# A change to a kernel

A Trainium2 kernel in raw Bass. Each change is traced through the code before it is run; then its result is given, and at the end why.

## The inputs

From the reference program:

~~~python
kernel_name = 'mk_xattn_ffn_d1_seqx_r8_4ef74f'
~~~

The reference program's inputs, by name, type and shape:

~~~text
x: float32 [32, 128, 128]
ctx_1024: float32 [32, 128, 128]
mask_BxS2_bf1: bool [32, 128]
L0_xattn_Wq: float32 [128, 128]
L0_xattn_Wkv: float32 [256, 128]
L0_xattn_Wc: float32 [128, 128]
L0_ffn_router_w: float32 [8, 128]
L0_ffn_w1: float32 [8, 512, 128]
L0_ffn_b1: float32 [8, 512]
L0_ffn_w2: float32 [8, 128, 512]
L0_ffn_b2: float32 [8, 128]
~~~

## The kernel

This version passes the check below. Parts that the changes do not touch are left out, as marked.

~~~python
from contextlib import ExitStack
import concourse.bass as bass
from concourse import mybir
F32 = mybir.dt.float32
BF16 = mybir.dt.bfloat16
U8 = mybir.dt.uint8
I32 = mybir.dt.int32
U32 = mybir.dt.uint32
ALU = mybir.AluOpType
ACT = mybir.ActivationFunctionType
AX = mybir.AxisListType
P = 128
BATCH, SEQ, D = 32, 128, 128
HEADS = 16
HD = D // HEADS
PAIRS = HEADS // 2
GB = 4
GROUPS = BATCH // GB
GT = GB * SEQ
EPS = 1e-5
EXPERTS, FF = 8, 512
FC = FF // P
# ... lines 23 to 26 left out
ROWS = SIDE_ROW + 6
# ... lines 28 to 30 left out
UW = 4 * SEQ
GAP_STEP = 9
PICKED_STEP = 14
ROUTER_STEPS = 40
DUMMY_STEP = 7
PADS_STEP = 10
TABLE_STEPS = 31
CREDIT = 1
RING = 3
LOOPED = 6
SHIFT_COLS = 6
TOKENS = BATCH * SEQ
TOPK = 2
REGION = TOKENS + P
ROW = D + 2
TILES = TOKENS * TOPK // P + EXPERTS - 1
# ... lines 47 to 53 stand in the diff
    import numpy as np
    rest, parts = np.float32(value), []
    for _ in range(3):
        bits = np.array(rest, np.float32).view(np.uint32)
        top = np.array((int(bits) & 0xFFFF0000), np.uint32).view(np.float32)
        parts.append(float(top))
        rest = np.float32(rest - top)
    return parts
def xattn_ffn(nc, x, ctx_t, mask, mask_t, wq_t, wkv_t, wc_t, router_t, w1_t, b1, w2_t, b2, out):
    stack = ExitStack()
    with stack:
        def sb(name, shape, dt=F32):
            return stack.enter_context(nc.sbuf_tensor(name, shape, dt))
        def ps(name, shape, dt=F32):
            return stack.enter_context(nc.psum_tensor(name, shape, dt))
        def sem(name):
            return stack.enter_context(nc.semaphore(name))
# ... lines 71 to 79 left out
        ident = sb("ident", [P, P])
# ... lines 81 to 97 left out
        stacks = sb("stacks", [P, 3 * RING * PAIRS * GT // 2])
        QW, KW = PAIRS * GT, PAIRS * GT // 2
        LAST = (GROUPS - 1) % RING
        others = [i for i in range(RING) if i != LAST]
        q_at = {i: n * QW for n, i in enumerate(others)}
        k_at = {i: len(others) * QW + n * KW for n, i in enumerate(others)}
        q_at[LAST], k_at[LAST] = len(others) * (QW + KW), RING * QW + len(others) * KW
        qstack = [stacks[:, q_at[i]:q_at[i] + QW].bitcast(BF16).rearrange("p (i h t) -> p i h t", i=PAIRS, h=2)
                  for i in range(RING)]
        kstack = [stacks[:, k_at[i]:k_at[i] + KW].bitcast(BF16).rearrange("p (i t) -> p i t", i=PAIRS) for i in range(RING)]
        negmax = sb("negmax", [P, PAIRS, 2])
        shift = [sb(f"shift{i}", [P, SHIFT_COLS, HEADS], BF16) for i in range(2)]
        shift_rest = sb("shift_rest", [P, HEADS])
        shift_t = [sb(f"shift_t{i}", [3 * HEADS, SEQ], BF16) for i in range(2)]
        probs = [sb(f"probs{i}", [P, HEADS * SEQ]) for i in range(2)]
        key_terms, query_terms = (t[0:GROUPS, 0:3 * GT].bitcast(BF16).rearrange("g (s t) -> g s t", s=6) for t in probs)
        values = [sb(f"values{i}", [P, GB, HEADS, HEADROOM]) for i in range(RING)]
        denom = sb("denom", [P, HEADS])
        attn_t = sb("attn_t", [P, HEADS // 4, SEQ])
        y = sb("y", [P, HEADS, HD])
        y_t = sb("y_t", [P, SEQ])
# ... lines 119 to 124 stand in the diff
        first_row_i = sb("first_row_i", [P, EXPERTS], I32)
        lane_i = sb("lane_i", [P, 1], I32)
        tile_lim_i = sb("tile_lim_i", [1, TOKENS // P], I32)
        tile_no_i = sb("tile_no_i", [1, TABLE], I32)
        before = sb("before", [P, P], BF16)
        ones_b = sb("ones_b", [P, P], BF16)
        def carve(region):
            at = [0]
            def take(words):
                at[0] += words
                assert at[0] <= region.shape[1], (at[0], region.shape)
# ... lines 136 to 142 stand in the diff
        found = [rows_all[:, k * BATCH * D:(k + 1) * BATCH * D].rearrange("p (b d) -> p b d", b=BATCH)
                 for k in range(TOPK)]
        by_batch = [take(BATCH * EXPERTS).rearrange("p (b e) -> p b e", b=BATCH) for _ in range(7)]
        logits, masked, tmp8, totals_a, totals_b, *chosen = by_batch
        picked = take(BATCH * EXPERTS // 2).bitcast(BF16).rearrange("p (b e) -> p b e", b=BATCH)
        top = [take(BATCH) for _ in range(2)]
        index, gap, ratio = (take(BATCH) for _ in range(3))
        share = [take(BATCH) for _ in range(2)]
        row_f = take(TOPK * BATCH)
        row_i = take(TOPK * BATCH).bitcast(U32).rearrange("p (k b) -> p k b", k=TOPK)
        xg = [take(ROW) for _ in range(TRING)]
        take = carve(values[2][:].rearrange("p b h c -> p (b h c)"))
        iota8, first_row, last_row, row_pad = (take(EXPERTS) for _ in range(4))
        pad_at = take(EXPERTS).bitcast(U32)
        lane = take(1)
        pad_row = take(ROW)
        y_out = [take(D) for _ in range(TRING)]
# ... lines 160 to 163 left out
        expert_of, start_of = (lone(TABLE).bitcast(I32) for _ in range(2))
# ... lines 165 to 171 left out
        xg_t = [flat[i][:, 0:P] for i in range(2)]
        biased = [flat[i][:, P:P + FF] for i in range(2)]
        hidden = [flat[i][:, P + FF:P + 2 * FF] for i in range(2)]
        y_sum = [flat[i][:, P + 2 * FF:2 * P + 2 * FF] for i in range(2)]
        smax = [ps(f"smax{i}", [P, 2, 2, SEQ]) for i in range(2)]
        sexp = [ps(f"sexp{i}", [P, 4, 2, SEQ]) for i in range(2)]
# ... lines 178 to 185 left out
        dispatch_d = nc.dram_tensor("dispatch_d", [EXPERTS * REGION + P, ROW], F32, kind="Internal").ap()
# ... lines 187 to 229 left out
        y_ready = sem("y_ready")
        yt_done = sem("yt_done")
        yt_copied = sem("yt_copied")
        proj_done = sem("proj_done")
        resid_done = sem("resid_done")
        out_stored = sem("out_stored")
        router_steps = sem("router_steps")
        ratio_done = sem("ratio_done")
        logits_done = sem("logits_done")
        rows_normed = sem("rows_normed")
        rows_copied = sem("rows_copied")
        rows_sent = sem("rows_sent")
        ranks_done = sem("ranks_done")
        pads_sent = sem("pads_sent")
        wait_taken = sem("wait_taken")
        idle_rows_stored = sem("idle_rows_stored")
        table_steps = sem("table_steps")
        bias_loaded = sem("bias_loaded")
        xg_loaded = [sem(f"xg_loaded{i}") for i in range(TRING)]
        xg_turned = sem("xg_turned")
# ... lines 250 to 256 stand in the diff
        y_gated = sem("y_gated")
        y_sent = [sem(f"y_sent{i}") for i in range(TRING)]
        found_loaded = [sem(f"found_loaded{i}") for i in range(GROUPS)]
        found_added = sem("found_added")
        ffn_loaded = sem("ffn_loaded")
        assert EXPERTS == GROUPS
        STACK_DMAS = len(K_PARTS) + 2 * len(Q_PARTS) + 2
        neg = bf16_parts(-1e9)
        def stacks_ready(eng, g, gp):
            eng.wait_ge(stacks_loaded[gp], 16 * STACK_DMAS * ((g - gp) // RING + 1))
# ... lines 267 to 273 stand in the diff
        count_ps = smax[0][:].rearrange("p i h q -> p (i h q)")[:, BATCH * EXPERTS:2 * BATCH * EXPERTS]
        normed_ps = [prep[:], up_ps[1]]
        logits_ps = up_ps[0][:, 0:BATCH * EXPERTS]
        TURNED = {1: (0,), 2: (1, 2), 3: (3, 4)}
        LATE = (5, 6, 7)
        EARLY = BATCH - GB
        LN_PARTS = ((0, 2 * GB), (2 * GB, BATCH), (0, EARLY), (EARLY, BATCH))
        APPLIED = {1: range(0, 9), 2: range(9, 18), 3: range(18, EARLY)}
        def ring_count(t, r):
            return 16 * ((t - r) // TRING + 1)
        block = stack.enter_context(nc.Block())
        @block.sync
        def _(sp):
            sp.dma_start(mask_rows8[:], mask).then_inc(masks_loaded, 16)
            sp.dma_start(mask_cols8[:], mask_t).then_inc(masks_loaded, 16)
            sp.dma_start(xs[:, 0:2 * GB, :], x[:, 0:2 * GB, :]).then_inc(x_loaded, 16)
# ... lines 290 to 292 left out
            sp.dma_start(router_sb[:], router_t).then_inc(ffn_loaded, 16)
# ... lines 294 to 298 left out
            def load_ctx(g, gp):
                sp.dma_start(ctx_sb[gp][:], ctx_t[:, bass.ds(g * GT, GT)]).then_inc(ctx_loaded[gp], 16)
                sp.dma_start(kmask[gp][:], mask_d[bass.ds(g, 1), :].to_broadcast([P, GT])).then_inc(ctx_loaded[gp], 16)
            def stack_part(gp, part, step, g):
                sp.wait_ge(k_split if step == "k" else q_split, 4 * g + (1, 3, 4)[part])
                for slot in range(len(K_PARTS)):
                    if step == "k" and K_PARTS[slot] == part:
                        sp.dma_start(kstack[gp][SLOT * slot:SLOT * (slot + 1)], kpart[part][:]).then_inc(stacks_loaded[gp], 16)
                    if step == "q" and Q_PARTS[slot] == part:
                        for hp in range(2):
                            row = SLOT * slot + HD * hp
                            sp.dma_start(qstack[gp][row:row + HD, :, hp, :],
                                         qpart[part][HALF * hp:HALF * (hp + 1), :]).then_inc(stacks_loaded[gp], 16)
            def load_terms(g, gp):
                for tile, terms, copies in ((kstack[gp], key_terms_d, PAIRS), (qstack[gp], query_terms_d, HEADS)):
                    src = terms[bass.ds(g, 1), :, :].rearrange("g s t -> (g s) t").rearrange("s (o t) -> s o t", o=1)
                    sp.dma_start(tile[SIDE_ROW:ROWS], src.to_broadcast([6, copies, GT])).then_inc(stacks_loaded[gp], 16)
            def load_shift(n, g, gp, b):
                sp.wait_ge(shift_copied, n + 1)
                rows = qstack[gp][SHIFT_ROW:ROWS].rearrange("s i h t -> s (i h) t")
                sp.dma_start(rows[:, :, b * SEQ:(b + 1) * SEQ], shift_t[b % 2][:]).then_inc(shift_loaded[b % 2], 16)
# ... lines 320 to 325 stand in the diff
                for side in "kq":
                    for part in range(3):
                        stack_part(g, part, side, g)
            sp.wait_ge(cleared, RING)
            for b in range(GB - 1):
                load_shift(b, 0, 0, b)
            def group(g, gp, next_group, second_next):
                ahead, two_ahead = (gp + 1) % RING, (gp + 2) % RING
                for weights, src in ((w1_sb, w1_t), (w2_sb, w2_t)):
                    sp.dma_start(weights[:, bass.ds(g, 1)], src[:, bass.ds(g, 1)]).then_inc(ffn_loaded, 16)
                if second_next:
                    load_ctx(g + 2, two_ahead)
                    sp.wait_ge(sexp_done, 8 * g + 2)
                    load_terms(g + 2, two_ahead)
                load_shift(GB * g + 3, g, gp, 3)
                if second_next:
                    for part in range(3):
                        stack_part(two_ahead, part, "k", g + 2)
                if next_group:
                    load_shift(GB * g + 4, g + 1, ahead, 0)
                if second_next:
                    stack_part(two_ahead, 0, "q", g + 2)
                if next_group:
                    load_shift(GB * g + 5, g + 1, ahead, 1)
                if second_next:
                    for part in (1, 2):
                        stack_part(two_ahead, part, "q", g + 2)
                if next_group:
                    load_shift(GB * g + 6, g + 1, ahead, 2)
            with sp.Fori(0, LOOPED // RING) as it:
                for gp in range(RING):
                    group(RING * it + gp, gp, True, True)
# ... lines 358 to 364 stand in the diff
            sp.wait_ge(rows_sent, 16 * TOPK * BATCH)
            sp.wait_ge(pads_sent, 16 * EXPERTS)
            sp.wait_ge(idle_rows_stored, 16)
            sp.wait_ge(table_steps, TABLE_STEPS)
# ... lines 369 to 381 stand in the diff
            for g in range(GROUPS):
                part = slice(GB * g, GB * (g + 1))
                for k in range(TOPK):
                    sp.dma_start(found[k][:, part, :], found_d[k, :, part, :]).then_inc(found_loaded[g], 16)
            for g in range(GROUPS):
                part = slice(GB * g, GB * (g + 1))
                sp.wait_ge(found_added, 2 * (g + 1))
                sp.dma_start(out[:, part, :], xs[:, part, :]).then_inc(out_stored, 16)
            sp.wait_ge(out_stored, 16 * GROUPS)
        @block.gpsimd
        def _(pool):
            nc.gpsimd.memset(ident[:], 0.0).then_inc(ident_zero, 1)
            nc.gpsimd.memset(ident_b[:], 0.0).then_inc(ident_zero, 1)
            pool.wait_ge(ident_zero, 2)
            for m in (ident, ident_b):
                nc.gpsimd.affine_select(out=m[:], in_=m[:], compare_op=ALU.not_equal, fill=1.0, base=0,
# ... lines 398 to 400 left out
            nc.gpsimd.iota(first_row_i[:], [[REGION, EXPERTS]], base=0, channel_multiplier=0).then_inc(ident_made, 1)
# ... lines 402 to 414 left out
            no_shift = zero[:].to_broadcast([P, GT])
            def split(g, src, parts, rest, src_ready, step):
                pool.wait_ge(src_ready, g + 1)
                nc.gpsimd.tensor_tensor(parts[0][:], src[:], no_shift, ALU.add).then_inc(step, 1)
                pool.wait_ge(step, 4 * g + 1)
                nc.gpsimd.tensor_tensor(rest[:], src[:], parts[0][:], ALU.subtract).then_inc(step, 1)
                pool.wait_ge(step, 4 * g + 2)
                nc.gpsimd.tensor_tensor(parts[1][:], rest[:], no_shift, ALU.add).then_inc(step, 1)
# ... lines 423 to 429 left out
            def invert_root(part):
                first, end = LN_PARTS[part]
                pool.wait_ge(ln_var, part + 1)
                nc.gpsimd.tensor_tensor(rstd[:, first:end], var_eps[:, first:end],
                                        minus_half[:, 0:1].to_broadcast([P, end - first]), ALU.pow).then_inc(ln_rstd, 1)
# ... lines 435 to 438 left out
            with pool.Fori(0, LOOPED // RING) as it:
                for gp in range(RING):
                    splits(RING * it + gp + 2, (gp + 2) % RING, True)
# ... lines 442 to 445 left out
            for b in range(BATCH):
                for k in range(TOPK):
                    nc.gpsimd.indirect_dma_start(
                        out=dispatch_d, out_offset=bass.IndirectOffsetOnAxis(ap=row_i[:, k, b:b + 1], axis=0),
                        in_=rows_out[:, b, k, :], in_offset=None).then_inc(rows_sent, 16)
            pool.wait_ge(table_steps, PADS_STEP)
            for e in range(EXPERTS):
                nc.gpsimd.indirect_dma_start(
                    out=dispatch_d, out_offset=bass.IndirectOffsetOnAxis(ap=pad_at[:, e:e + 1], axis=0),
                    in_=pad_row, in_offset=None).then_inc(pads_sent, 16)
            def store_tile(t, r, first=False):
                if not first:
                    pool.wait_ge(wait_taken, t)
                pool.wait_ge(y_gated, t + 1)
                nc.gpsimd.tensor_tensor(wait_taker[:], zero[:], zero[:], ALU.add).then_inc(wait_taken, 1)
                nc.gpsimd.indirect_dma_start(
# ... lines 462 to 473 stand in the diff
                act.wait_ge(xqt_done, g + 1)
                if not first:
                    act.wait_ge(q_done, g)
                nc.scalar.activation(xq_t[:], prep[:], ACT.Copy).then_inc(xqt_copied, 1)
            def copy_q(g, first=False):
                act.wait_ge(q_done, g + 1)
                if not first:
                    act.wait_ge(q_split, 4 * g)
                nc.scalar.activation(q32[:], prep[:], ACT.Copy).then_inc(q_copied, 1)
            def copy_v(g, gp, first=False):
                act.wait_ge(v_done, g + 1)
                if not first:
                    act.wait_ge(attn_done, 4 * (g - 1))
                nc.scalar.activation(values[gp][:, :, :, 0:HD],
                                     prep[:].rearrange("p (b h d) -> p b h d", b=GB, d=HD),
                                     ACT.Copy).then_inc(v_copied, 1)
            def copy_shift(n, b, first=False):
                act.wait_ge(shift_turned, n + 1)
                if not first:
# ... lines 493 to 498 left out
            def exp(n, np_, u, free):
# ... lines 500 to 503 left out
                nc.scalar.activation(probs[np_][:, u * w:(u + 1) * w],
                                     sexp[u][:].rearrange("p i h q -> p (i h q)"), ACT.Exp).then_inc(exp_done, 1)
# ... lines 506 to 540 left out
                        copy_q(g + 2)
                    if b == 2 and next_group:
                        copy_v(g + 1, (gp + 1) % RING)
                    for turned in TURNED.get(b, ()) if not next_group else ():
                        copy_normed(turned)
            with act.Fori(0, LOOPED // RING) as it:
                for gp in range(RING):
                    group(RING * it + gp, gp, True, True)
            group(GROUPS - 2, 0, True, False)
            group(GROUPS - 1, 1, False, False)
            copy_yt(BATCH)
            for g in LATE:
                copy_normed(g)
            act.wait_ge(router_steps, GAP_STEP)
            nc.scalar.activation(ratio, gap, ACT.Exp).then_inc(ratio_done, 1)
            def copy_xg(t, i):
# ... lines 557 to 579 stand in the diff
            def turn_xq(g):
                pe.wait_ge(xq_ready, GB * (g + 1))
                for b in range(GB):
                    last = nc.tensor.transpose(prep[:, b * SEQ:(b + 1) * SEQ], xq[:, b, :], ident[:])
                last.then_inc(xqt_done, 1)
            def project_q(g):
                pe.wait_ge(xqt_copied, g + 1)
                nc.tensor.matmul(prep[:], wq_sb[:], xq_t[:], start=True, stop=True).then_inc(q_done, 1)
            def project_k(g, gp):
                ctx_ready(pe, g, gp)
                nc.tensor.matmul(prep[:], wkv_sb[:, 0:D], ctx_sb[gp][:], start=True, stop=True).then_inc(k_done, 1)
            def project_v(g, gp):
                for b in range(GB):
                    last = nc.tensor.matmul(prep[:, b * D:(b + 1) * D], ctx_sb[gp][:, b * SEQ:(b + 1) * SEQ],
                                            wkv_sb[:, D:2 * D], start=True, stop=True)
                last.then_inc(v_done, 1)
# ... lines 596 to 599 left out
            def scores_for_max(g, gp, j, free):
# ... lines 601 to 604 left out
                for i in range(2):
                    for hp in range(2):
                        last = nc.tensor.matmul(smax[j % 2][:, i, hp, :], qstack[gp][0:ROWS, 2 * u + i, hp, ks],
                                                kstack[gp][0:ROWS, 2 * u + i, ks], start=True, stop=True)
                last.then_inc(smax_done, 1)
            def scores_for_exp(n, b, gp, u, free):
# ... lines 611 to 613 left out
                for i in range(4):
                    last = nc.tensor.matmul(sexp[u][:, i, :, :], kstack[gp][0:ROWS, 4 * u + i, ks],
                                            qstack[gp][0:ROWS, 4 * u + i, :, ks], start=True, stop=True)
                last.then_inc(sexp_done, 1)
            def attend(n, b, gp):
                pe.wait_ge(exp_done, 2 * n + 2)
                pe.wait_ge(y_ready, n + 1)
                for h in range(HEADS):
                    rows = slice(HEADROOM * (h % 4), HEADROOM * (h % 4 + 1))
                    last = nc.tensor.matmul(attn_ps[rows, h // 4, :], values[gp][:, b, h, :],
                                            probs[b % 2][:, h * SEQ:(h + 1) * SEQ], start=True, stop=True)
                last.then_inc(attn_done, 1)
            def turn_heads(n):
                pe.wait_ge(attn_copied, n + 1)
                for c in range(HEADS // 4):
                    last = nc.tensor.transpose(tail[:, c * P:(c + 1) * P], attn_t[:, c, :], ident[:])
                last.then_inc(heads_done, 1)
            def turn_y(n):
                pe.wait_ge(y_ready, n + 1)
                nc.tensor.transpose(prep[:, 0:SEQ], y[:].rearrange("p h d -> p (h d)"), ident[:]).then_inc(yt_done, 1)
# ... lines 634 to 636 left out
            def project_router(g):
                pe.wait_ge(xqt_copied, GROUPS + g + 1)
                for b in range(GB):
                    n = GB * g + b
                    last = nc.tensor.matmul(logits_ps[:, n * EXPERTS:(n + 1) * EXPERTS], normed_t[g % 2][:, b * SEQ:(b + 1) * SEQ],
                                            router_sb[:], start=True, stop=True)
                last.then_inc(logits_done, 1)
            def turn_rows(g, finished):
# ... lines 645 to 649 left out
                for b in range(GB):
                    last = nc.tensor.transpose(normed_ps[g % 2][:, b * SEQ:(b + 1) * SEQ], rows_out[:, GB * g + b, 0, 0:D],
                                               ident[:])
                last.then_inc(xqt_done, 1)
# ... lines 654 to 678 left out
            def group(g, gp, next_group, second_next):
                ahead, two_ahead = (gp + 1) % RING, (gp + 2) % RING
                for b in range(GB):
# ... lines 682 to 710 left out
                        pe.wait_ge(resid_done, n + 1)
                        turn_shift(n + 3, (b + 3) % GB)
                    if more:
                        scores_for_exp(n + 1, nb, ngp, 1, True)
                    if next_group:
                        scores_for_max(g + 1, ahead, UNITS * b + 2, True)
                    if b < 2 and second_next or b == 2 and next_group:
                        pe.wait_ge(shift_copied, n + 4)
                    if b == 0 and second_next:
                        project_k(g + 2, two_ahead)
                    if b == 1 and second_next:
                        turn_xq(g + 2)
                    if b == 2 and next_group:
                        project_v(g + 1, ahead)
                    if next_group:
                        scores_for_max(g + 1, ahead, UNITS * b + 3, True)
                    if b == 1 and second_next:
                        project_q(g + 2)
                    if b == 1 and not next_group:
                        pe.wait_ge(ffn_loaded, 16 * (1 + 2 * EXPERTS))
                    for turned in TURNED.get(b, ()) if not next_group else ():
                        turn_rows(turned, n)
            with pe.Fori(0, LOOPED // RING) as it:
                for gp in range(RING):
                    group(RING * it + gp, gp, True, True)
            group(GROUPS - 2, 0, True, False)
            group(GROUPS - 1, 1, False, False)
            pe.wait_ge(xqt_copied, GROUPS + LATE[0])
            turn_y(BATCH)
            project_y(BATCH)
            for g in LATE:
                turn_rows(g, BATCH)
            project_router(GROUPS - 1)
            pe.wait_ge(router_steps, PICKED_STEP)
            all_picked = picked.rearrange("p b e -> p (b e)")
            nc.tensor.matmul(before_ps, before[:], all_picked, start=True, stop=True)
            nc.tensor.matmul(count_ps, ones_b[:], all_picked, start=True, stop=True).then_inc(ranks_done, 1)
            def turn_tile(t, i, r, first=False):
                pe.wait_ge(xg_loaded[r], ring_count(t, r))
                if not first:
                    pe.wait_ge(xg_copied, t)
# ... lines 752 to 791 stand in the diff
            def step(ins):
                steps[0] += 1
                ins.then_inc(mask_prep, 1)
            nc.vector.memset(y[:], 0.0).then_inc(y_ready, 1)
            nc.vector.memset(xs_all[:, 0, :], 0.0).then_inc(shift_cleared, 1)
            dve.wait_ge(masks_loaded, 32)
            step(nc.vector.tensor_copy(mask_rows[:], mask_rows8[:]))
            step(nc.vector.tensor_scalar(mask_cols[:], mask_cols8[:], float(HD) ** -0.5, None, ALU.mult))
            step(nc.vector.memset(key_terms[:, 3:6, :], 1.0))
            step(nc.vector.memset(query_terms[:, 3:6, :], 0.0))
            dve.wait_ge(mask_prep, 4)
            for i in range(2):
                nc.vector.memset(shift[i][:], 0.0).then_inc(shift_cleared, 1)
            for s in range(3):
                step(nc.vector.tensor_scalar(key_terms[:, s, :], mask_rows[:], -neg[s], neg[s], ALU.mult, ALU.add))
                step(nc.vector.tensor_copy(query_terms[:, s, :], mask_rows[:]))
            def clear_stack(i):
                nc.vector.memset(stacks[:, q_at[i]:q_at[i] + QW].bitcast(U32), 0).then_inc(cleared, 1)
# ... lines 810 to 812 left out
            def row_moments(part):
                at = slice(*LN_PARTS[part])
                dve.wait_ge(ln_stats, BATCH * (part // 2) + at.stop)
                nc.vector.tensor_tensor(mean_sum[:, at], stats[:, at, 1], stats[:, at, 4], ALU.add).then_inc(ln_moments, 1)
                nc.vector.tensor_tensor(mean_diff[:, at], stats[:, at, 1], stats[:, at, 4], ALU.subtract).then_inc(ln_moments, 1)
                nc.vector.tensor_tensor(moment_sum[:, at], stats[:, at, 2], stats[:, at, 5], ALU.add).then_inc(ln_moments, 1)
                dve.wait_ge(ln_moments, 6 * part + 3)
                nc.vector.tensor_scalar(mean[:, at], mean_sum[:, at], 0.5, None, ALU.mult).then_inc(ln_moments, 1)
                nc.vector.scalar_tensor_tensor(out=diff_sq[:, at], in0=mean_diff[:, at], scalar=0.25, in1=mean_diff[:, at],
                                               op0=ALU.mult, op1=ALU.mult).then_inc(ln_moments, 1)
                nc.vector.tensor_scalar(moment_sum[:, at], moment_sum[:, at], 1.0 / D, EPS,
                                        ALU.mult, ALU.add).then_inc(ln_moments, 1)
                dve.wait_ge(ln_moments, 6 * part + 6)
                nc.vector.tensor_tensor(var_eps[:, at], moment_sum[:, at], diff_sq[:, at], ALU.add).then_inc(ln_var, 1)
            def scale_queries(part):
                at = slice(*LN_PARTS[part])
                dve.wait_ge(ln_rstd, part + 1)
                nc.vector.tensor_tensor(qscale[:, at], rstd[:, at], mask_cols[:, at], ALU.mult).then_inc(ln_scale, 1)
                dve.wait_ge(ln_scale, part + 1)
            def layernorm_apply(g, first=False):
                if not first:
                    dve.wait_ge(xqt_done, g)
                for b in range(GB):
                    n = GB * g + b
                    one = slice(n, n + 1) if isinstance(n, int) else bass.ds(n, 1)
                    nc.vector.tensor_scalar(xq[:, b, :], xs[:, n, :], mean[:, one], qscale[:, one],
                                            ALU.subtract, ALU.mult).then_inc(xq_ready, 1)
            def mask_k(g, gp, first=False):
                dve.wait_ge(k_done, g + 1)
                ctx_ready(dve, g, gp)
                if not first:
# ... lines 844 to 850 left out
            def split_shift(n, b, first=False):
                dve.wait_ge(max_taken, UNITS * (n + 1))
                if not first:
                    dve.wait_ge(shift_turned, n - 1)
                src = negmax[:].rearrange("p i h -> p (i h)")
                part = shift[b % 2]
                nc.vector.tensor_copy(part[:, 0, :], src).then_inc(shift_split, 1)
                dve.wait_ge(shift_split, 4 * n + 1)
                nc.vector.tensor_tensor(shift_rest[:], src, part[:, 0, :], ALU.subtract).then_inc(shift_split, 1)
# ... lines 860 to 863 left out
            def normalise(n):
# ... lines 865 to 868 left out
                nc.vector.tensor_tensor(y[:], heads_ps[:, :, 0:HD],
                                        denom[:].rearrange("p (h o) -> p h o", o=1).to_broadcast([P, HEADS, HD]),
                                        ALU.mult).then_inc(y_ready, 1)
            def residual(n):
                dve.wait_ge(proj_done, n + 1 + CREDIT)
                nc.vector.tensor_tensor(xs_all[:, n, :], xs_all[:, n, :], prep[:, 0:D], ALU.add).then_inc(resid_done, 1)
# ... lines 875 to 925 left out
            with dve.Fori(0, LOOPED // RING) as it:
                for gp in range(RING):
                    group(RING * it + gp, gp, True, True)
# ... lines 929 to 945 left out
            for dst, src in ((first_row, first_row_i), (iota8, iota_i), (lane, lane_i), (tile_lim, tile_lim_i), (tile_no, tile_no_i)):
                link(nc.vector.tensor_copy(dst, src[:]))
# ... lines 948 to 953 left out
            def wide(t):
                return t.rearrange("p (b o) -> p b o", o=1).to_broadcast([P, BATCH, EXPERTS])
            ids = iota8.rearrange("p (o e) -> p o e", o=1).to_broadcast([P, BATCH, EXPERTS])
            dve.wait_ge(logits_done, GROUPS)
            did(nc.vector.tensor_copy(logits, logits_ps.rearrange("p (b e) -> p b e", b=BATCH)))
            for k, src in enumerate((logits, masked)):
                did(nc.vector.tensor_reduce(top[k], src, AX.X, ALU.max))
# ... lines 961 to 963 left out
                did(nc.vector.tensor_tensor(tmp8, src, wide(top[k]), ALU.is_equal))
                did(nc.vector.scalar_tensor_tensor(out=tmp8, in0=tmp8, scalar=-float(EXPERTS), in1=ids,
                                                   op0=ALU.mult, op1=ALU.add))
                did(nc.vector.tensor_reduce(index, tmp8, AX.X, ALU.min))
                did(nc.vector.scalar_tensor_tensor(out=chosen[k], in0=ids, scalar=-float(EXPERTS), in1=wide(index),
                                                   op0=ALU.add, op1=ALU.is_equal))
                if not k:
                    did(nc.vector.scalar_tensor_tensor(out=masked, in0=chosen[0], scalar=-3.0e38, in1=logits,
                                                       op0=ALU.mult, op1=ALU.add))
            did(nc.vector.tensor_tensor(picked, chosen[0], chosen[1], ALU.add))
            assert routed[0] == PICKED_STEP, routed[0]
            dve.wait_ge(ratio_done, 1)
            did(nc.vector.tensor_scalar(index, ratio, 1.0, None, ALU.add))
# ... lines 977 to 984 left out
            for n in range(SCAN_STEPS):
                hop, a, b = 1 << n, totals[n % 2], totals[(n + 1) % 2]
                did(nc.vector.tensor_copy(b[:, 0:hop, :], a[:, 0:hop, :]))
                did(nc.vector.tensor_tensor(b[:, hop:, :], a[:, hop:, :], a[:, 0:BATCH - hop, :], ALU.add))
            total, rank = totals[SCAN_STEPS % 2], totals[(SCAN_STEPS + 1) % 2]
            did(nc.vector.tensor_tensor(rank[:, 0, :], before_ps[:, 0:EXPERTS], first_row, ALU.add))
            did(nc.vector.tensor_tensor(rank[:, 1:, :], total[:, 0:BATCH - 1, :],
                                        first_row.rearrange("p (o e) -> p o e", o=1).to_broadcast([P, BATCH - 1, EXPERTS]),
                                        ALU.add))
            did(nc.vector.tensor_tensor(rank[:, 1:, :], rank[:, 1:, :],
                                        before_ps[:, EXPERTS:].rearrange("p (b e) -> p b e", e=EXPERTS), ALU.add))
            for k in range(TOPK):
                did(nc.vector.tensor_tensor(chosen[k], chosen[k], rank, ALU.mult))
                did(nc.vector.tensor_reduce(row_f[:, k * BATCH:(k + 1) * BATCH], chosen[k], AX.X, ALU.add))
            did(nc.vector.tensor_copy(row_i.rearrange("p k b -> p (k b)"), row_f))
            assert routed[0] == ROUTER_STEPS, routed[0]
            link(nc.vector.tensor_tensor(last_row, total[:, BATCH - 1, :], first_row, ALU.add))
            link(nc.vector.tensor_scalar(row_pad, last_row, lane, None, ALU.add))
# ... lines 1003 to 1005 left out
            link(nc.vector.tensor_tensor(over, used.rearrange("p (e o) -> p e o", o=1).to_broadcast([1, EXPERTS, TOKENS // P]),
                                         tile_lim.rearrange("p (o j) -> p o j", o=1).to_broadcast([1, EXPERTS, TOKENS // P]),
                                         ALU.is_gt))
            link(nc.vector.tensor_reduce(tiles, over, AX.X, ALU.add))
            link(nc.vector.tensor_copy(ends[0], tiles))
            for n, hop in enumerate((1, 2, 4)):
                a, b = ends[n % 2], ends[(n + 1) % 2]
                link(nc.vector.tensor_copy(b[:, 0:hop], a[:, 0:hop]))
                link(nc.vector.tensor_tensor(b[:, hop:], a[:, hop:], a[:, 0:EXPERTS - hop], ALU.add))
            wide_no = tile_no.rearrange("p (t o) -> p t o", o=1).to_broadcast([1, TABLE, EXPERTS])
            def by_expert(t):
                return t.rearrange("p (o e) -> p o e", o=1).to_broadcast([1, TABLE, EXPERTS])
            link(nc.vector.tensor_tensor(passed, wide_no, by_expert(ends[1]), ALU.is_ge))
            link(nc.vector.tensor_reduce(expert_f, passed, AX.X, ALU.add))
            link(nc.vector.tensor_tensor(passed2, passed, by_expert(tiles), ALU.mult))
            link(nc.vector.tensor_reduce(tile_f[0], passed2, AX.X, ALU.add))
            link(nc.vector.tensor_tensor(tile_f[1], tile_no, tile_f[0], ALU.subtract))
            link(nc.vector.tensor_scalar(tile_f[2], expert_f, float(EXPERTS), float(P), ALU.is_lt, ALU.mult))
            link(nc.vector.tensor_tensor(tile_f[0], tile_f[1], tile_f[2], ALU.mult))
            link(nc.vector.scalar_tensor_tensor(out=tile_f[1], in0=expert_f, scalar=float(REGION), in1=tile_f[0],
                                                op0=ALU.mult, op1=ALU.add))
            link(nc.vector.tensor_copy(start_of, tile_f[1]))
            link(nc.vector.tensor_scalar(tile_f[2], expert_f, float(EXPERTS - 1), None, ALU.min))
# ... lines 1029 to 1052 stand in the diff
                for k in range(TOPK):
                    nc.vector.tensor_tensor(xs[:, part, :], xs[:, part, :], found[k][:, part, :], ALU.add).then_inc(found_added, 1)
                    if not k:
                        dve.wait_ge(found_added, 2 * g + 1)
def kernel(x, ctx_1024, mask_BxS2_bf1, L0_xattn_Wq, L0_xattn_Wkv, L0_xattn_Wc, L0_ffn_router_w, L0_ffn_w1, L0_ffn_b1,
           L0_ffn_w2, L0_ffn_b2):
    import numpy as np
    import concourse.bacc as bacc
    from concourse import mybir as mb
    from concourse.bass_utils import run_bass_kernel_spmd
    def lay(a):
        return np.ascontiguousarray(a)
    def pair_columns(w_t):
        return w_t.reshape(D, PAIRS, 2, HD).transpose(0, 2, 3, 1).reshape(D, D)
    x, ctx = np.asarray(x), np.asarray(ctx_1024)
    mask = np.asarray(mask_BxS2_bf1).view(np.uint8)
    wkv_t = np.asarray(L0_xattn_Wkv).T
    arrays = {
# ... lines 1071 to 1078 left out
        "w1_t": lay(np.asarray(L0_ffn_w1).transpose(2, 0, 1)),
        "b1": lay(np.asarray(L0_ffn_b1).reshape(1, EXPERTS * FF)),
        "w2_t": lay(np.asarray(L0_ffn_w2).reshape(EXPERTS, D, FC, P).transpose(3, 0, 2, 1)),
# ... lines 1082 to 1090 left out
~~~

## The check

Each version is built for the chip and then run in the instruction-level simulator with its race detector on. The run must end, and the outputs must be finite and agree with the reference within bounds. A version can fail by a data race, a semaphore race, a deadlock, NaN or inf, wrong values, a read of memory that it has not written, or a refusal by the build. The simulator fills memory that was never written with NaN and refuses most reads of bytes that still belong to an earlier tile.

## Change 1, to the kernel above

~~~diff
--- before.py
+++ after.py
@@ -47,7 +47,6 @@
 TABLE = TILES + 5
 SCAN_STEPS = 5
 TRING = 8
-LOOPED_TILES = (TILES - 2) // TRING * TRING
 DROPPED = 2 * TOKENS + 1
 HEADROOM = 32
 def bf16_parts(value):
@@ -119,6 +118,7 @@
         router_sb = sb("router_sb", [P, EXPERTS])
         w1_sb = sb("w1_sb", [P, EXPERTS, FF])
         w2_sb = sb("w2_sb", [P, EXPERTS, FC, D])
+        b1_cols = sb("b1_cols", [P, EXPERTS * FC])
         wait_taker = sb("wait_taker", [P, 1])
         iota_i = sb("iota_i", [P, EXPERTS], I32)
         place_i = sb("place_i", [P, TOPK, BATCH], I32)
@@ -136,7 +136,6 @@
                 return region[:, at[0] - words:at[0]]
             return take
         take = carve(stacks[:])
-        b1_sb = stacks[:, q_at[LAST]:q_at[LAST] + EXPERTS * FF]
         b2_sb = stacks[:, k_at[LAST]:k_at[LAST] + EXPERTS * D]
         rows_all = take(BATCH * TOPK * ROW)
         rows_out = rows_all.rearrange("p (b k r) -> p b k r", b=BATCH, k=TOPK)
@@ -250,7 +249,6 @@
         xg_copied = sem("xg_copied")
         up_done = sem("up_done")
         bias_added = sem("bias_added")
-        hidden_turned = sem("hidden_turned")
         gelu_done = sem("gelu_done")
         down_done = sem("down_done")
         y_summed = sem("y_summed")
@@ -267,7 +265,6 @@
         def ctx_ready(eng, g, gp):
             eng.wait_ge(ctx_loaded[gp], 32 * ((g - gp) // RING + 1))
         up_ps = [smax[i][:].rearrange("p i h q -> p (i h q)") for i in range(2)]
-        turned_ps = [sexp[0][:].rearrange("p i h q -> p (i h q)")[:, i * FF:(i + 1) * FF] for i in range(2)]
         down_ps = [sexp[1][:].rearrange("p i h q -> p (i h q)")[:, i * FF:i * FF + D] for i in range(2)]
         xg_ps = [prep[:, 0:P], tail[:, 0:P]]
         before_ps = smax[0][:].rearrange("p i h q -> p (i h q)")[:, 0:BATCH * EXPERTS]
@@ -320,6 +317,7 @@
             load_ctx(0, 0)
             load_ctx(1, 1)
             sp.dma_start(xs[:, 2 * GB:, :], x[:, 2 * GB:, :]).then_inc(x_rest_loaded, 16)
+            sp.dma_start(b1_cols[:], b1.rearrange("o (c p) -> p (o c)", p=P), allow_slow_non_contiguous=True).then_inc(bias_loaded, 16)
             for g in range(2):
                 sp.wait_ge(cleared, g + 1)
                 load_terms(g, g)
@@ -358,7 +356,6 @@
             group(GROUPS - 2, 0, True, False)
             group(GROUPS - 1, 1, False, False)
             sp.wait_ge(attn_done, BATCH + CREDIT)
-            sp.dma_start(b1_sb, b1.to_broadcast([P, EXPERTS * FF])).then_inc(bias_loaded, 16)
             sp.dma_start(b2_sb, b2.to_broadcast([P, EXPERTS * D])).then_inc(bias_loaded, 16)
             sp.wait_ge(table_steps, DUMMY_STEP)
             sp.dma_start(dispatch_d[EXPERTS * REGION:, :], pad_row).then_inc(idle_rows_stored, 16)
@@ -369,13 +366,12 @@
             def load_tile(t, r, reuse):
                 if reuse:
                     sp.wait_ge(y_sent[r], ring_count(t - TRING, r))
-                at = sp.value_load(start_of[0:1, bass.ds(t, 1)], min_val=0, max_val=EXPERTS * REGION)
+                at = sp.value_load(start_of[0:1, t:t + 1], min_val=0, max_val=EXPERTS * REGION)
                 sp.dma_start(xg[r], dispatch_d[bass.ds(at, P), :]).then_inc(xg_loaded[r], 16)
             for t in range(TRING):
                 load_tile(t, t, False)
-            with sp.Fori(0, (TILES + 1) // TRING - 1) as it:
-                for r in range(TRING):
-                    load_tile(TRING * it + TRING + r, r, True)
+            for t in range(TRING, TILES):
+                load_tile(t, t % TRING, True)
             for r in range(TRING):
                 sp.wait_ge(y_sent[r], 16 * ((TILES - 1 - r) // TRING + 1))
             found_d = result_d.rearrange("(k p b) d -> k p b d", k=TOPK, b=BATCH)
@@ -462,12 +458,8 @@
                     out=result_d, out_offset=bass.IndirectOffsetOnAxis(ap=xg[r][:, D + 1:D + 2].bitcast(U32), axis=0),
                     in_=y_out[r], in_offset=None, bounds_check=TOPK * TOKENS - 1,
                     oob_is_err=False).then_inc(y_sent[r], 16)
-            store_tile(0, 0, True)
-            with pool.Fori(0, LOOPED_TILES // TRING) as it:
-                for j in range(TRING):
-                    store_tile(TRING * it + j + 1, (j + 1) % TRING)
-            for t in range(1 + LOOPED_TILES, TILES):
-                store_tile(t, t % TRING)
+            for t in range(TILES):
+                store_tile(t, t % TRING, t == 0)
         @block.scalar
         def _(act):
             def copy_xqt(g, first=False):
@@ -557,23 +549,18 @@
                 act.wait_ge(xg_turned, t + 1)
                 nc.scalar.activation(xg_t[i], xg_ps[i], ACT.Copy).then_inc(xg_copied, 1)
             def gelu(t, i):
-                act.wait_ge(hidden_turned, t + 1)
-                nc.scalar.activation(hidden[i], turned_ps[i], ACT.Gelu).then_inc(gelu_done, 1)
+                act.wait_ge(bias_added, t + 1)
+                nc.scalar.activation(hidden[i], biased[i], ACT.Gelu).then_inc(gelu_done, 1)
             def gate_y(t, i, r):
                 act.wait_ge(y_summed, t + 1)
                 nc.scalar.activation(y_out[r], y_sum[i], ACT.Copy, scale=xg[r][:, D:D + 1]).then_inc(y_gated, 1)
-            def tile_step(t, j):
-                copy_xg(t + 1, (j + 1) % 2)
-                gelu(t, j % 2)
-                gate_y(t - 1, (j + 1) % 2, (j - 1) % TRING)
             copy_xg(0, 0)
-            copy_xg(1, 1)
-            gelu(0, 0)
-            with act.Fori(0, LOOPED_TILES // TRING) as it:
-                for j in range(TRING):
-                    tile_step(TRING * it + j + 1, j + 1)
-            for t in range(1 + LOOPED_TILES, TILES):
-                tile_step(t, t)
+            for t in range(TILES):
+                if t + 1 < TILES:
+                    copy_xg(t + 1, (t + 1) % 2)
+                gelu(t, t % 2)
+                if t:
+                    gate_y(t - 1, (t - 1) % 2, (t - 1) % TRING)
             gate_y(TILES - 1, (TILES - 1) % 2, (TILES - 1) % TRING)
         @block.tensor
         def _(pe):
@@ -752,40 +739,35 @@
                 nc.tensor.transpose(xg_ps[i], xg[r][:, 0:D], ident[:]).then_inc(xg_turned, 1)
             def up(t, i, e):
                 pe.wait_ge(xg_copied, t + 1)
-                nc.tensor.matmul(up_ps[i], xg_t[i], w1_sb[:].rearrange("p e f -> p (e f)")[:, bass.ds(e * FF, FF)],
-                                 start=True, stop=True).then_inc(up_done, 1)
-            def turn_hidden(t, i):
-                pe.wait_ge(bias_added, t + 1)
+                if t >= 2:
+                    pe.wait_ge(bias_added, t - 1)
                 for c in range(FC):
-                    last = nc.tensor.transpose(turned_ps[i][:, c * P:(c + 1) * P], biased[i][:, c * P:(c + 1) * P], ident[:])
-                last.then_inc(hidden_turned, 1)
+                    last = nc.tensor.matmul(up_ps[i][:, c * P:(c + 1) * P],
+                                            w1_sb[:].rearrange("p e f -> p (e f)")[:, bass.ds(e * FF + c * P, P)],
+                                            xg_t[i], start=True, stop=True)
+                last.then_inc(up_done, 1)
             def down(t, i, e):
                 pe.wait_ge(gelu_done, t + 1)
+                if t >= 2:
+                    pe.wait_ge(y_summed, t - 1)
                 for c in range(FC):
                     last = nc.tensor.matmul(down_ps[i], hidden[i][:, c * P:(c + 1) * P],
                                             w2_sb[:].rearrange("p e c d -> p (e c d)")[:, bass.ds(e * FF + c * D, D)],
                                             start=(c == 0), stop=(c == FC - 1))
                 last.then_inc(down_done, 1)
             def expert_reg(t):
-                return pe.value_load(expert_of[0:1, bass.ds(t, 1)], min_val=0, max_val=EXPERTS - 1)
-            def tile_steps(first, js):
-                before_e, e = expert_reg(first + js[0] - 1), expert_reg(first + js[0])
-                for j in js:
-                    t = first + j
-                    up(t, j % 2, e)
-                    turn_tile(t + 1, (j + 1) % 2, (j + 1) % TRING)
-                    down(t - 1, (j + 1) % 2, before_e)
-                    before_e, e = e, (expert_reg(t + 1) if j != js[-1] else None)
-                    turn_hidden(t, j % 2)
+                return pe.value_load(expert_of[0:1, t:t + 1], min_val=0, max_val=EXPERTS - 1)
             pe.wait_ge(table_steps, TABLE_STEPS)
             turn_tile(0, 0, 0, True)
-            up(0, 0, expert_reg(0))
-            turn_tile(1, 1, 1, True)
-            turn_hidden(0, 0)
-            with pe.Fori(0, LOOPED_TILES // TRING) as it:
-                tile_steps(TRING * it, range(1, TRING + 1))
-            tile_steps(0, range(1 + LOOPED_TILES, TILES))
-            down(TILES - 1, (TILES - 1) % 2, expert_reg(TILES - 1))
+            before_e, e, next_e = None, expert_reg(0), expert_reg(1)
+            for t in range(TILES):
+                up(t, t % 2, e)
+                if t + 1 < TILES:
+                    turn_tile(t + 1, (t + 1) % 2, (t + 1) % TRING)
+                if t:
+                    down(t - 1, (t - 1) % 2, before_e)
+                before_e, e, next_e = e, next_e, (expert_reg(t + 2) if t + 2 < TILES else None)
+            down(TILES - 1, (TILES - 1) % 2, before_e)
         @block.vector
         def _(dve):
             steps = [0]
@@ -1029,24 +1011,27 @@
             link(nc.vector.tensor_copy(expert_of, tile_f[2]))
             assert table[0] == TABLE_STEPS, table[0]
             def expert_reg(t):
-                return dve.value_load(expert_of[0:1, bass.ds(t, 1)], min_val=0, max_val=EXPERTS - 1)
+                return dve.value_load(expert_of[0:1, t:t + 1], min_val=0, max_val=EXPERTS - 1)
             def add_bias(t, i, e):
                 dve.wait_ge(up_done, t + 1)
-                nc.vector.tensor_tensor(biased[i], up_ps[i], b1_sb[:, bass.ds(e * FF, FF)], ALU.add).then_inc(bias_added, 1)
+                if t >= 2:
+                    dve.wait_ge(gelu_done, t - 1)
+                bias = b1_cols[:, bass.ds(e * FC, FC)].rearrange("p (c o) -> p c o", o=1).to_broadcast([P, FC, P])
+                nc.vector.tensor_tensor(biased[i].rearrange("p (c t) -> p c t", c=FC),
+                                        up_ps[i].rearrange("p (c t) -> p c t", c=FC), bias, ALU.add).then_inc(bias_added, 1)
             def sum_y(t, i, e):
                 dve.wait_ge(down_done, t + 1)
+                if t >= 2:
+                    dve.wait_ge(y_gated, t - 1)
                 nc.vector.tensor_tensor(y_sum[i], down_ps[i], b2_sb[:, bass.ds(e * D, D)], ALU.add).then_inc(y_summed, 1)
-            def tile_step(t, j):
-                add_bias(t, j % 2, expert_reg(t))
-                sum_y(t - 1, (j + 1) % 2, expert_reg(t - 1))
             dve.wait_ge(bias_loaded, 32)
-            add_bias(0, 0, expert_reg(0))
-            with dve.Fori(0, LOOPED_TILES // TRING) as it:
-                for j in range(TRING):
-                    tile_step(TRING * it + j + 1, j + 1)
-            for t in range(1 + LOOPED_TILES, TILES):
-                tile_step(t, t)
-            sum_y(TILES - 1, (TILES - 1) % 2, expert_reg(TILES - 1))
+            before_e, e = None, expert_reg(0)
+            for t in range(TILES):
+                add_bias(t, t % 2, e)
+                if t:
+                    sum_y(t - 1, (t - 1) % 2, before_e)
+                before_e, e = e, (expert_reg(t + 1) if t + 1 < TILES else None)
+            sum_y(TILES - 1, (TILES - 1) % 2, before_e)
             for g in range(GROUPS):
                 part = slice(GB * g, GB * (g + 1))
                 dve.wait_ge(found_loaded[g], 32)
~~~

### Trace

1. The hunks in order.
 - `LOOPED_TILES` is removed.
 - `b1_cols` `[P, 32]` F32 is added: 128 bytes per partition.
 - `b1_sb`, a view of `stacks`, is removed; `b2_sb` stays.
 - Semaphore `hidden_turned` is removed.
 - `turned_ps`, both banks of `sexp[0]`, is removed.
 - SP: the b1 load moves early and targets `b1_cols`, still `bias_loaded` +16; only b2 loads after attention.
 - SP: tile loads are unrolled over 8..70.
 - Pool: the store loop is unrolled.
 - ACT: gelu reads `biased` and waits `bias_added`; its loop is unrolled.
 - PE: `up` becomes four matmuls with w1 stationary, `turn_hidden` goes, waits `bias_added` and `y_summed` are added, and registers are prefetched.
 - DVE: bias becomes a per-partition column, with waits `gelu_done` and `y_gated` added.

2. Constants. `TILES` = 4096*2/128 + 7 = 71 and `TABLE` = 76. Old `LOOPED_TILES` = 69//8*8 = 64. The old SP loop ran 72//8 - 1 = 8 trips and so loaded tile 71 too, matching the old `turn_tile(t + 1)` at t = 70. Now SP loads 0..70, PE turns 0..70 under `if t + 1 < TILES`, and ACT copies 0..70. The largest table index is 70, inside 76. The three counts agree.

3. Bias layout. `b1.rearrange("o (c p) -> p (o c)", p=P)` puts b1[c*128 + p] at row p, column c. `o` has size 1, so (o c) is one step of 128. Column e*4 + c then holds b1[e*512 + c*128 + p], which is feature c*128 + p of expert e. The source has an element-sized last run, about 4096 descriptors; over 16 engines that is 256 each, far below the 65,535 limit the Trainium skill gives in "DMA: Bandwidth & Descriptors". The call passes `allow_slow_non_contiguous=True`; whether the builder accepts that name cannot be confirmed from printed lines.

4. Is `b1_cols` ready before its first read? It is a tensor of its own, so the early DMA overlaps no stack use. `dve.wait_ge(bias_loaded, 32)` requires both DMAs in full, since each contributes 16 and only those two increment it. No partial sum can reach 32.

5. Shapes in `up`. The stationary operand is w1_sb[:, e*512 + c*128 : +128], rows = d and columns = 128 features. The moving operand is `xg_t[i]`, rows = d and columns = tokens. The product is features by tokens in `up_ps[i][:, c*128:(c+1)*128]`. Four slices fill 512 fp32, the single bank of `smax[i]`. Each matmul has start=True: it clears bits of the whole bank but leaves data, and no slice accumulates afterwards, so the earlier slices survive.
 The largest offset is 7*512 + 384 + 128 = 4096, the exact width of w1. A register offset on a stationary SBUF operand is new for this function; no printed rule forbids it.

6. Shapes downstream. `add_bias` views bank and output as [P, 4, 128] and broadcasts `b1_cols` [P, 4, 1] along tokens. One PSUM input and one SBUF input are legal for VectorE, and all is fp32. `gelu` gives hidden[feature, c, token]. `down` takes `hidden[i][:, c*P:(c+1)*P]` as stationary with features on partitions, against w2 at e*512 + c*128, w2_t being laid [P, E, FC, D]. The result is tokens by D. The layout of `hidden` is the one the removed transpose used to produce, so the algebra holds.

7. Reuse of `up_ps`. `up(2)` writes bank 0 after `bias_added >= 1`, so add_bias(0) has read it. Middle, t = 35: wait 34, tiles 0..33 read. Last, t = 70: wait 69, tiles 0..68. PE writes bank i only while DVE can be reading bank 1-i. For t = 0, `smax[0]` held `before_ps` and `count_ps`; PE waits `table_steps` 31, whose chain follows the ranks. For t = 1, `smax[1]` held `normed_ps[1]`; `project_router(7)` on PE already waited `xqt_copied` 16, after the last copy.

8. Reuse of `biased`. add_bias(t) waits `gelu_done >= t - 1`, so gelu(t-2) has read the buffer. With `turn_hidden` gone, ACT is its only reader.

9. Could `gelu(t)` overwrite `hidden[t%2]` while `down(t-2)` reads it? gelu(t) waits only `bias_added`, t+1. That needs `up_done` t+1, fired by the last matmul of up(t). In PE order down(t-2) is issued in iteration t-1, before up(t). The Trainium skill's "TensorE: Matmul & The Clock Gate" says matmuls start and end in program order, so down(t-2) is complete. For t = 2: down(0) comes in iteration 1, up(2) in iteration 2.

10. Reuse of `xg_t` and `xg_ps`. copy_xg(t+1) overwrites what up(t-1) read, after `xg_turned` t+2; turn_tile(t+1) sits behind up(t) on PE. turn_tile(1) now waits `xg_copied >= 1`, which up(0) has just waited for. turn_tile(t) waits t, one more than its two-buffer need.

11. `down_ps`, `y_sum`, `y_out`. The two `down_ps` views start 512 words apart in `sexp[1]`, so they are separate banks. down(t) waits `y_summed >= t - 1`. sum_y(t) waits `y_gated >= t - 1`. y_out[r] is rewritten by gate_y(t) only after tile t was loaded, and SP loaded it after `y_sent[r]` for t-8, including its full 16.

12. Can the queues lock? Iteration t:
 - PE: up(t) [xg_copied t+1, bias_added t-1], turn(t+1) [xg_copied t+1], down(t-1) [gelu_done t, y_summed t-2].
 - ACT: copy(t+1), gelu(t), gate(t-1) [y_summed t].
 - DVE: bias(t) [up_done t+1, gelu_done t-1], sum(t-1) [down_done t, y_gated t-2].
 At t = 0, turn(0), copy(0), up(0), bias(0), and turn(1), copy(1), gelu(0) proceed. At t = 1, up(1) needs copy(1), available. down(0) needs gelu(0); sum(0) then gate(0) follow. At t = 8, turn(9) needs the reload of slot 1, which needs store 1, whose gate ran at ACT iteration 2. At t = 70, no turn or copy; final down(70) needs gelu(70), sum(70) needs y_gated 69, and gate(69) makes 70. Every wait points backwards.

13. Registers. PE starts with experts 0 and 1 and shifts: iteration 1 uses before_e = 0, e = 1; the final `down` gets before_e = expert 70. DVE shifts likewise. Three loaded values live at once plus offset temporaries is moderate if the builder frees registers; the unrolled 71 loads per engine are the remaining build exposure.

14. End of tiles. SP waits `y_sent[r]` for 16*((70-r)//8+1): 9 stores for r <= 6, 8 for r = 7, total 71. Pool issues exactly those, with `first` at t = 0. The `found` loads follow them.

15. Weighing: no race, lock or layout fault follows from the printed lines. The riskiest new access is gelu writing `hidden[i]`, closed by `last.then_inc(up_done, 1)` behind down(t-2) on PE. Residual doubt is the builder's view of the DMA flag, the register-offset stationary operand and register count. The forecast is a pass.

Verdict before the run: it passes the check (chance of passing: 82 in 100).

### Result

The version was refused by the build.

~~~text
AssertionError: a register-held lhsT / LDWEIGHTS address is not supported with float32 operands
  line 1073, in kernel: xattn_ffn(nc, *args, out)
  line 565, in xattn_ffn: @block.tensor
  line 764, in _: up(t, t % 2, e)
  line 745, in up: last = nc.tensor.matmul(up_ps[i][:, c * P:(c + 1) * P],
~~~

## Trying a fix

The message refuses a float32 lhsT whose address is held in a register; its lines 745 and 764 point at the matmul in `up` and its call. Change 1 swapped the operands there: `xg_t[i]`, at a fixed address, had been stationary, and the w1 slice at `bass.ds(e * FF + c * P, P)` now is, with e read from `expert_of`. Step 5 noted this operand but let it pass. `down` keeps its register offset on the moving w2. One repair is to give w1 a fixed address while keeping features on the partitions. DVE already has e, so it can copy the expert's 512 columns into one of two buffers. The former `b1_sb` range, words 12288 to 16383 of `stacks`, offers 4096 words where 1024 suffice.

~~~diff
--- before.py
+++ after.py
@@ -137,4 +137,5 @@
             return take
         take = carve(stacks[:])
+        w1_now = [stacks[:, q_at[LAST] + i * FF:q_at[LAST] + (i + 1) * FF] for i in range(2)]
         b2_sb = stacks[:, k_at[LAST]:k_at[LAST] + EXPERTS * D]
         rows_all = take(BATCH * TOPK * ROW)
@@ -250,4 +251,5 @@
         up_done = sem("up_done")
         bias_added = sem("bias_added")
+        w1_staged = sem("w1_staged")
         gelu_done = sem("gelu_done")
         down_done = sem("down_done")
@@ -738,11 +740,12 @@
                     pe.wait_ge(xg_copied, t)
                 nc.tensor.transpose(xg_ps[i], xg[r][:, 0:D], ident[:]).then_inc(xg_turned, 1)
-            def up(t, i, e):
+            def up(t, i):
                 pe.wait_ge(xg_copied, t + 1)
+                pe.wait_ge(w1_staged, t + 1)
                 if t >= 2:
                     pe.wait_ge(bias_added, t - 1)
                 for c in range(FC):
                     last = nc.tensor.matmul(up_ps[i][:, c * P:(c + 1) * P],
-                                            w1_sb[:].rearrange("p e f -> p (e f)")[:, bass.ds(e * FF + c * P, P)],
+                                            w1_now[i][:, c * P:(c + 1) * P],
                                             xg_t[i], start=True, stop=True)
                 last.then_inc(up_done, 1)
@@ -762,5 +765,5 @@
             before_e, e, next_e = None, expert_reg(0), expert_reg(1)
             for t in range(TILES):
-                up(t, t % 2, e)
+                up(t, t % 2)
                 if t + 1 < TILES:
                     turn_tile(t + 1, (t + 1) % 2, (t + 1) % TRING)
@@ -1013,4 +1016,8 @@
             def expert_reg(t):
                 return dve.value_load(expert_of[0:1, t:t + 1], min_val=0, max_val=EXPERTS - 1)
+            def stage_w1(t, i, e):
+                if t >= 2:
+                    dve.wait_ge(up_done, t - 1)
+                nc.vector.tensor_copy(w1_now[i], w1_sb[:].rearrange("p e f -> p (e f)")[:, bass.ds(e * FF, FF)]).then_inc(w1_staged, 1)
             def add_bias(t, i, e):
                 dve.wait_ge(up_done, t + 1)
@@ -1026,10 +1033,15 @@
                 nc.vector.tensor_tensor(y_sum[i], down_ps[i], b2_sb[:, bass.ds(e * D, D)], ALU.add).then_inc(y_summed, 1)
             dve.wait_ge(bias_loaded, 32)
+            dve.wait_ge(ffn_loaded, 16 * (1 + 2 * EXPERTS))
             before_e, e = None, expert_reg(0)
+            stage_w1(0, 0, e)
             for t in range(TILES):
+                next_e = expert_reg(t + 1) if t + 1 < TILES else None
+                if t + 1 < TILES:
+                    stage_w1(t + 1, (t + 1) % 2, next_e)
                 add_bias(t, t % 2, e)
                 if t:
                     sum_y(t - 1, (t - 1) % 2, before_e)
-                before_e, e = e, (expert_reg(t + 1) if t + 1 < TILES else None)
+                before_e, e = e, next_e
             sum_y(TILES - 1, (TILES - 1) % 2, before_e)
             for g in range(GROUPS):
~~~

Every lhsT of `up` now has a fixed address. `stage_w1(t + 1)` waits until `up(t - 1)` has read its buffer, and `up(t)` waits for `w1_staged` t + 1, issued one DVE iteration earlier, so no cycle arises. The buffers use freed words after `bias_loaded` and add no allocation. One semaphore replaces the removed one. The three live DVE values and faults later in the unrolled build remain risks, but a pass is likely. Chance of passing: 80 in 100.

The patched version passed the check.

The run confirms that the build accepts `w1_now[i]` as lhsT and that values and races pass; it was not run on a chip. The patch cures the fault and keeps the features-by-tokens result without the transpose. It gives up reading `w1_sb` in place: DVE makes 71 copies of 512 columns. The `up_done` wait in `stage_w1(t + 1)` repeats what `add_bias(t - 1)` has already waited for. No other printed float32 lhsT has a register offset.

## Why change 1 failed

The rule comes from the build's own message: a float32 stationary operand needs an address fixed when the kernel is built. The rule looks at the form of the operand, so the first call, t = 0 and c = 0, already breaks it, and no loop count or semaphore matters. Before the change the kernel met it because `xg_t[i]` was stationary and the register only chose the moving slice.

On a chip. The build refuses this version, so no program exists and nothing reaches a chip.

The trace in hindsight. Step 5 went wrong. It found the exact operand and closed on "no printed rule forbids it". Its arithmetic on the range, 7*512 + 384 + 128 = 4096, is right but does not bear on legality. Step 15 listed "the register-offset stationary operand" as residual doubt, yet still forecast a pass.

The printed code gave a warning short of proof: neither the removed call nor `down` puts a register offset on the stationary side. That should have ranked above the gelu access named as riskiest, which step 9 had closed through `last.then_inc(up_done, 1)`.

The wait counts in steps 7 to 12 and the 71 stores in step 14 recount correctly. Step 13's worry about registers did not come true: the patched version keeps the unrolled loads and builds.

To carry over. When a change swaps the two operands of a matmul, check which one now carries a register-held offset: with float32 operands this builder refuses it on lhsT, while a register-offset slice of `w1_sb` was accepted as the moving operand.
